# A change to a kernel

A Trainium2 kernel in raw Bass. Each change is traced through the code before it is run; then its result is given, and at the end why.

## The inputs

From the reference program:

~~~python
kernel_name = 'mk_macaron_d1_jaxref_r4_ecbefa'
_drawn_inputs = setup_inputs
def setup_inputs(seed: int=0):
    np.random.seed(seed)
    _w = jnp.asarray
    def _L0_attn_setup():
        import jax, jax.numpy as jnp
        import numpy as np
        EPS = 1.1920929e-07
        def _rms(x):
            return x * jax.lax.rsqrt(jnp.mean(x * x, axis=-1, keepdims=True) + EPS)
        key = jax.random.key(seed)
        k0, k1, k2, k3 = jax.random.split(key, 4)
        B, S, D, DFF = (4, 512, 512, 2048)
        x = jax.random.normal(k0, (B, S, D), dtype=jnp.float32)
        w_qkv = jax.random.normal(k1, (3 * D, D), dtype=jnp.float32) * 0.02
        w_swiglu = jax.random.normal(k2, (2 * DFF, D), dtype=jnp.float32) * 0.02
        w_out = jax.random.normal(k3, (D, DFF), dtype=jnp.float32) * 0.02
        return {'x': x, 'w_qkv': w_qkv, 'w_swiglu': w_swiglu, 'w_out': w_out}
    _L0_attn_in = _L0_attn_setup()
    def _L0_ffn_setup():
        import jax, jax.numpy as jnp
        import numpy as np
        K = 2
        SCALING = 16.0 / 16.0
        key = jax.random.key(seed)
        ks = jax.random.split(key, 7)
        B, T, D, O, E, R = (2, 1024, 512, 512, 8, 16)
        return {'x': jax.random.normal(ks[0], (B, T, D), dtype=jnp.float32), 'W': jax.random.normal(ks[1], (O, D), dtype=jnp.float32) * (1.0 / np.sqrt(D)), 'b': jax.random.normal(ks[2], (O,), dtype=jnp.float32) * 0.02, 'lora_A': jax.random.normal(ks[3], (E, R, D), dtype=jnp.float32) * (1.0 / np.sqrt(D)), 'lora_B': jax.random.normal(ks[4], (E, O, R), dtype=jnp.float32) * 0.02, 'gate_w': jax.random.normal(ks[5], (E, D), dtype=jnp.float32) * 0.02, 'gate_b': jax.random.normal(ks[6], (E,), dtype=jnp.float32) * 0.02}
    _L0_ffn_in = _L0_ffn_setup()
    _d = {'L0_attn_x': _L0_attn_in['x'], 'L0_attn_w_qkv': _L0_attn_in['w_qkv'], 'L0_attn_w_swiglu': _L0_attn_in['w_swiglu'], 'L0_attn_w_out': _L0_attn_in['w_out'], 'L0_ffn_W': _L0_ffn_in['W'], 'L0_ffn_b': _L0_ffn_in['b'], 'L0_ffn_lora_A': _L0_ffn_in['lora_A'], 'L0_ffn_lora_B': _L0_ffn_in['lora_B'], 'L0_ffn_gate_w': _L0_ffn_in['gate_w'], 'L0_ffn_gate_b': _L0_ffn_in['gate_b']}
    _x0 = _d['L0_attn_x']
    _d['L0_attn_x'] = jax.random.normal(jax.random.fold_in(jax.random.key(seed), 1), (4, 1024, 512), dtype=_x0.dtype)
    del _x0
    return _d
def setup_inputs(seed=0):
    import zlib
    import numpy as np
    out = dict(_drawn_inputs(seed))
    spreads = {}
    factors = {'L0_attn_w_qkv': 8.0,
     'L0_attn_w_swiglu': 8.0,
     'L0_attn_w_out': 8.0,
     'L0_ffn_b': 4.645,
     'L0_ffn_gate_b': 23.551}
    for name, (base, spread) in spreads.items():
        noise = np.random.default_rng([zlib.crc32(name.encode()), seed]).standard_normal(out[name].shape)
        drawn = base * np.exp(spread * noise) if base else spread * noise
        out[name] = jnp.asarray(drawn.astype(out[name].dtype))
    for name, factor in factors.items():
        out[name] = (out[name] * factor).astype(out[name].dtype)
    return out
~~~

## The kernel

This version passes the check below. Parts that the changes do not touch are left out, as marked.

~~~python
from contextlib import ExitStack
import numpy as np
import concourse.bass as bass
from concourse import mybir
from concourse.alu_op_type import AluOpType as ALU
F32 = mybir.dt.float32
F32R = mybir.dt.float32r
U32 = mybir.dt.uint32
ACT = mybir.ActivationFunctionType
P = 128
D = 512
KT = D // P
E, R = 8, 16
ER = E * R
AG = ER + E
DFF = 2048
NF = DFF // P
TOKENS = 4096
SEQ = 1024
CHUNK = 512
TPC = CHUNK // P
NCH = TOKENS // CHUNK
CPS = SEQ // CHUNK
LN_EPS = 1e-5
RMS_EPS = 1.1920929e-07
SUM_EPS = 1e-6
O_AG = 0
O_B = O_AG + KT * AG
O_W = O_B + D
O_K = O_W + KT * D
O_V = O_K + KT * D
O_Q = O_V + KT * D
RES = O_Q + KT * D
PIECES = 8
PIECE = RES // PIECES
assert PIECE * PIECES == RES and PIECES % 2 == 0
REC = 2 * D + D
PART = 512
SLOTS = {
    0: ["T1"], 2: ["AG1"], 3: ["SK", "LN3"], 4: ["TG1"], 5: ["T3"], 6: ["WB1"], 7: ["AG3"], 8: ["T2"],
    9: ["TG3"], 10: ["K"], 11: ["V"], 12: ["Q"], 13: ["TW", "LN1"], 14: ["TWV", "TE"], 15: ["WB3", "Y"],
}
STAGE1 = ("SK", "LN1", "T1", "AG1", "TG1", "WB1", "T2", "K", "V", "Q", "TW", "TWV", "TE", "Y")
STAGE3 = ("LN3", "T3", "AG3", "TG3", "WB3")
def chunk_items(with1, with3, first=False):
    for f in range(NF):
        t = f // TPC
        if f == 0:
            main = [[] if first else ["out_a"], [] if first else ["out_b"], ["gate"], ["up"]]
        elif f == 1 and first:
            main = [["gate"], ["out_a"], ["up"], ["out_b"]]
        else:
            main = [["gate"], ["out_a"], ["up"], ["out_b"]]
        for q in range(4):
            for name in main[q]:
                yield name, f, t
            if q < 3:
                yield f"split{q}", f, t
            for name in SLOTS.get(4 * (f % TPC) + q, ()):
                if (name in STAGE1 and with1) or (name in STAGE3 and with3) or (name == "SK" and t == 0):
                    yield name, f, t
def build_program(nc, x, resident, stream, half_bias, gate_bias, consts, out):
    with ExitStack() as ctx:
        def sb(name, shape, dt=F32):
            return ctx.enter_context(nc.sbuf_tensor(name, shape, dt))
        def bank(name):
            return ctx.enter_context(nc.psum_tensor(name, [P, 512], F32))
        def sem(name):
            return ctx.enter_context(nc.semaphore(name))
        res_hi, res_lo = sb("res_hi", [P, RES], F32R), sb("res_lo", [P, RES], F32R)
        raw = [sb(f"raw{i}", [P, REC]) for i in range(2)]
# ... lines 72 to 78 left out
        x0 = [sb(f"x0_{i}", [P, D]) for i in range(2)]
        x1 = sb("x1", [P, D])
# ... lines 81 to 83 left out
        w_tok, wv_tok, eq_tok = sb("w_tok", [P, D]), sb("wv_tok", [P, D]), sb("eq_tok", [P, D])
        cum_w, cum_wv, yf = sb("cum_w", [P, D]), sb("cum_wv", [P, D]), sb("yf", [P, D])
        carry_w, carry_wv = sb("carry_w", [P, KT]), sb("carry_wv", [P, KT])
# ... lines 87 to 89 left out
        norm = {k: sb(f"norm{k}", [P, D]) for k in (1, 2, 3)}
        xt_hi = {k: sb(f"xt_hi{k}", [P, D], F32R) for k in (1, 2, 3)}
        xt_lo = {k: sb(f"xt_lo{k}", [P, D], F32R) for k in (1, 2, 3)}
        bn6 = {k: sb(f"bn6_{k}", [P, 6]) for k in (1, 2, 3)}
        mv = {k: sb(f"mv{k}", [P, 2]) for k in (1, 2, 3)}
        ve = {k: sb(f"ve{k}", [P, 2]) for k in (1, 2, 3)}
        rs = {k: sb(f"rs{k}", [P, 2]) for k in (1, 2, 3)}
# ... lines 97 to 107 left out
        gt_hi = {k: sb(f"gt_hi{k}", [P, P], F32R) for k in (1, 3)}
        gt_lo = {k: sb(f"gt_lo{k}", [P, P], F32R) for k in (1, 3)}
# ... lines 110 to 113 left out
        bank_g, bank_u = bank("bank_g"), bank("bank_u")
        bank_o = [bank(f"bank_o{t}") for t in range(TPC)]
        bank_x = [bank("bank_x0"), bank("bank_x1")]
        BANK = {"T1": 0, "AG1": 0, "TG1": 0, "WB1": 0, "T2": 0, "K": 0, "V": 1, "Q": 0, "TW": 1,
                "TWV": 0, "TE": 1, "T3": 1, "AG3": 1, "TG3": 1, "WB3": 1}
        S = {}
        for name in (
            "const_loaded", "bias_ready", "const_ready", "res_hi_ready", "res_lo_ready",
# ... lines 122 to 136 left out
        raw_loaded = [sem("raw0_loaded"), sem("raw1_loaded")]
        x_loaded = [sem("x0_loaded"), sem("x1_loaded")]
        out_stored = [sem(f"out_stored{t}") for t in range(TPC)]
        def after(eng, name, count):
            if not (isinstance(count, int) and count <= 0):
                eng.wait_ge(S[name], count)
        def apart(eng):
            eng.nop(nofuse=True)
# ... lines 145 to 152 left out
            def end(self):
                assert self.done == self.per, (self.done, self.per)
        def f32(ap):
            return ap.bitcast(F32)
        def sp_load_record(sp, f, ring):
            sp.dma_start(raw[ring][:, :], stream[f % NF]).then_inc(raw_loaded[ring], 16)
        def sp_item(sp, name, f, t, c, last):
            j, m = c + 1, 4 * (c - 1) + t
            if name == "gate" and not (last and f == NF - 1):
                after(sp, "rec_hi_ready", 3 * (NF * c + f + 1))
                after(sp, "rec_lo_ready", 3 * (NF * c + f + 1))
                sp_load_record(sp, f + 2, f % 2)
            elif name == "T1":
                sp_load_x(sp, 4 * j + t, t)
            elif name == "WB3":
                sp_store(sp, m, t, (c - 1) if isinstance(c, int) else None, PAR[0])
        def sp_load_x(sp, n, t):
            after(sp, "x1_ready", n)
            sp.dma_start(x0[(t + 1) % 2][:, :], x[bass.ds((n + 1) * P, P), :]).then_inc(x_loaded[(t + 1) % 2], 16)
        PAR = [0]
# ... lines 173 to 190 left out
        def res_need(end):
            return -(-end // PIECE)
        def pe_item(pe, name, f, t, c, par):
# ... lines 194 to 221 left out
                               rec_hi[ring][:, 2 * D:REC], rec_lo[ring][:, 2 * D:REC], f == 1, f == 0)
                last.then_inc(S["out_done"], 1)
            elif name in STAGE1:
                pe_stage1(pe, name, n, m)
            elif name in STAGE3:
                pe_stage3(pe, name, n, m)
        def pe_stage1(pe, name, n, m):
            if name not in BANK:
                return
            b = bank_x[BANK[name]]
            if name == "T1":
                after(pe, "cumwv_ready", n)
                after(pe, "norm1", n + 1)
                pe_transpose4(pe, b, norm[1]).then_inc(S["t1_done"], 1)
            elif name == "AG1":
# ... lines 237 to 251 left out
            elif name == "K":
                pe.wait_ge(S["res_lo_ready"], res_need(O_V))
                after(pe, "xt_lo2", n + 1)
                pe_from_x(pe, 2, b[:, :], O_K, D).then_inc(S["k_done"], 1)
            elif name == "V":
                pe.wait_ge(S["res_lo_ready"], res_need(O_Q))
                after(pe, "den_ready", n)
# ... lines 259 to 274 left out
        def pe_stage3(pe, name, n, m):
            if name not in BANK:
                return
            b = bank_x[BANK[name]]
            den = n if not isinstance(n, int) else min(n, TPC * NCH)
            if name == "T3":
                after(pe, "den_ready", den)
                after(pe, "x3_ready", m)
                after(pe, "norm3", m + 1)
                pe_transpose4(pe, b, norm[3]).then_inc(S["t3_done"], 1)
            elif name == "AG3":
                after(pe, "xt_lo3", m + 1)
                pe_from_x(pe, 3, b[:, 0:AG], O_AG, AG).then_inc(S["ag3_done"], 1)
            elif name == "TG3":
                after(pe, "gated3", m + 1)
                pe.transpose(b[:, 0:P], gated[3][:, :], ident).then_inc(S["tg3_done"], 1)
            elif name == "WB3":
                if not (isinstance(n, int) and n >= TPC * NCH):
                    after(pe, "den_ready", n + 1)
                after(pe, "gt_lo3", m + 1)
                pe_from_x(pe, 3, b[:, :], O_W, D, stop=False)
                mm3(pe, b[:, :], gt_hi[3][:, :], gt_lo[3][:, :], res_hi[:, O_B:O_W], res_lo[:, O_B:O_W],
                    False, True).then_inc(S["wb3_done"], 1)
        def act_item(act, name, f, t, c, par):
# ... lines 299 to 301 left out
                after(act, "g_done", F + 1)
                after(act, "hlo_ready", F)
                act.activation(hid[:, :], bank_g[:, :], ACT.Tanh, scale=0.5).then_inc(S["tanh_ready"], 1)
            elif name == "up":
                after(act, "h_ready", F + 1)
                after(act, "out_done", 2 * (F - 1))
                act.activation(h_hi[ring][:, :], hid[:, :], ACT.Copy).then_inc(S["hhi_ready"], 1)
            elif name.startswith("split"):
                split_hi(act, int(name[-1]), 1 - ring, f + 1, F + 1, c)
            elif name in STAGE1:
                act_stage1(act, name, n, t, c, 1 - par)
            elif name in STAGE3:
                act_ffn(act, name, 3, m)
        def split_wait_ring(eng, part, F):
            if part == 0:
                after(eng, "g_done", F - 1)
            elif part == 1:
                after(eng, "u_done", F - 1)
            else:
                after(eng, "out_done", 2 * (F - 2))
        def raw_count(f, c):
            return 16 * (PIECES // 2 + NF // 2 * c + f // 2 + 1)
        def split_hi(act, part, ring, f, F, c):
            cols = slice(part * PART, (part + 1) * PART)
            if part == 0:
                act.wait_ge(raw_loaded[ring], raw_count(f, c))
            split_wait_ring(act, part, F)
            act.activation(rec_hi[ring][:, cols], raw[ring][:, cols], ACT.Copy).then_inc(S["rec_hi_ready"], 1)
        def act_ffn(act, name, k, n):
            if name == f"T{k}":
                after(act, f"t{k}_done", n + 1)
                after(act, f"wb{k}_done", n)
                act.activation(xt_hi[k][:, :], bank_x[BANK[name]][:, :], ACT.Copy).then_inc(S[f"xt_hi{k}"], 1)
            elif name == f"AG{k}":
                after(act, f"top{k}", n + 1)
                act.activation(ex[k][:, :], top[k][:, 0:1], ACT.Exp, bias=top[k][:, 1:2],
                               scale=-1.0).then_inc(S[f"ex{k}"], 1)
            elif name == f"TG{k}":
                after(act, f"tg{k}_done", n + 1)
                act.activation(gt_hi[k][:, :], bank_x[BANK[name]][:, 0:P], ACT.Copy).then_inc(S[f"gt_hi{k}"], 1)
        def act_stage1(act, name, n, t, c, par):
            act_ffn(act, name, 1, n)
            if name == "T2":
                after(act, "t2_done", n + 1)
                after(act, "q_done", n)
                act.activation(xt_hi[2][:, :], bank_x[0][:, :], ACT.Copy).then_inc(S["xt_hi2"], 1)
            elif name in ("K", "Q"):
                k = name.lower()
                dst, gone, ready, sign = ((w_tok, "tw_done", "w_ready", 1) if k == "k" else
                                          (eq_tok, "te_done", "eq_ready", -1))
                after(act, f"{k}_done", n + 1)
                after(act, gone, n)
                act.activation(dst[:, :], bank_x[BANK[name]][:, :], ACT.Square,
                               accum_out=qk_sum[k][:, :]).then_inc(S[f"{k}_sum"], 1)
                after(act, f"{k}_scale", n + 1)
                act.activation(dst[:, :], bank_x[BANK[name]][:, :], ACT.Exp,
                               scale=(qk_r["k"] if sign > 0 else q_neg)[:, 0:1]).then_inc(S[ready], 1)
            elif name == "Y":
                after(act, "yf_ready", n + 1)
                after(act, "u_done", NF * c)
                act.activation(y_hi[par][:, :, t * P:(t + 1) * P], yf[:, :].rearrange("p (k m) -> p k m", k=KT),
                               ACT.Copy).then_inc(S["yhi_ready"], 1)
        def dve_item(dve, name, f, t, c, par):
            n, m, F = 4 * (c + 1) + t, 4 * (c - 1) + t, NF * c + f
            ring = f % 2
            if name == "gate":
                after(dve, "tanh_ready", F + 1)
                o = Order(dve, "h_order", 1, F)
                o(dve.scalar_tensor_tensor(out=hid[:, :], in0=hid[:, :], scalar=1.0, in1=bank_g[:, :],
                                           op0=ALU.add, op1=ALU.mult))
                o.end()
            elif name == "up":
                after(dve, "u_done", F + 1)
                dve.tensor_tensor(hid[:, :], hid[:, :], bank_u[:, :], ALU.mult).then_inc(S["h_ready"], 1)
                after(dve, "hhi_ready", F + 1)
                dve.tensor_tensor(h_lo[ring][:, :], hid[:, :], f32(h_hi[ring][:, :]),
                                  ALU.subtract).then_inc(S["hlo_ready"], 1)
            elif name in ("out_a", "out_b"):
# ... lines 380 to 386 left out
            elif name.startswith("split"):
                split_lo(dve, int(name[-1]), 1 - ring, F + 1)
            elif name in STAGE1:
                dve_stage1(dve, name, n, t, c, 1 - par)
            elif name in STAGE3:
                dve_stage3(dve, name, m, t, 1 - par)
        def split_lo(dve, part, ring, F):
            cols = slice(part * PART, (part + 1) * PART)
            after(dve, "rec_hi_ready", 3 * F + part + 1)
            split_wait_ring(dve, part, F)
            dve.tensor_tensor(rec_lo[ring][:, cols], raw[ring][:, cols], f32(rec_hi[ring][:, cols]),
                              ALU.subtract).then_inc(S["rec_lo_ready"], 1)
        def dve_ffn(dve, name, k, n):
            if name == f"T{k}":
                after(dve, f"xt_hi{k}", n + 1)
                dve.tensor_tensor(xt_lo[k][:, :], bank_x[BANK[name]][:, :], f32(xt_hi[k][:, :]),
                                  ALU.subtract).then_inc(S[f"xt_lo{k}"], 1)
            elif name == f"AG{k}":
                b = bank_x[BANK[name]]
                o = Order(dve, f"gate{k}_order", 8, n)
                after(dve, f"ag{k}_done", n + 1)
                o(dve.tensor_tensor(lg[k][:, :], b[:, ER:AG], gbias[:, :], ALU.add))
# ... lines 409 to 427 left out
                                  ALU.mult).then_inc(S[f"gated{k}"], 1)
            elif name == f"TG{k}":
                after(dve, f"gt_hi{k}", n + 1)
                dve.tensor_tensor(gt_lo[k][:, :], bank_x[BANK[name]][:, 0:P], f32(gt_hi[k][:, :]),
                                  ALU.subtract).then_inc(S[f"gt_lo{k}"], 1)
        def dve_ln1(dve, n, t):
            o = Order(dve, "ln1_order", 1, n)
            dve.wait_ge(x_loaded[t % 2], XCOUNT(n, t))
            o(dve.bn_stats(bn6[1][:, :], x0[t % 2][:, :]))
            apart(dve)
            dve.bn_aggr(mv[1][:, :], bn6[1][:, :]).then_inc(S["stats1"], 1)
            after(dve, "rstd1", n + 1)
            after(dve, "t1_done", n)
            dve.tensor_scalar(norm[1][:, :], x0[t % 2][:, :], mv[1][:, 0:1], rs[1][:, 0:1],
                              ALU.subtract, ALU.mult).then_inc(S["norm1"], 1)
        def XCOUNT(n, t):
            return 8 * (n - t % 2) + 16
        def dve_stage1(dve, name, n, t, c, par):
            j = c + 1
            if name == "LN1":
                dve_ln1(dve, n + 1, (t + 1) % TPC)
            dve_ffn(dve, name, 1, n)
            if name == "WB1":
                o = Order(dve, "ln2_order", 1, n)
                after(dve, "wb1_done", n + 1)
                after(dve, "resid1", n + 1)
                dve.scalar_tensor_tensor(out=x1[:, :], in0=bank_x[0][:, :], scalar=0.5, in1=x0[t % 2][:, :],
                                         op0=ALU.mult, op1=ALU.add).then_inc(S["x1_ready"], 1)
                after(dve, "x1_ready", n + 1)
                o(dve.bn_stats(bn6[2][:, :], x1[:, :]))
                apart(dve)
                dve.bn_aggr(mv[2][:, :], bn6[2][:, :]).then_inc(S["stats2"], 1)
                after(dve, "rstd2", n + 1)
                after(dve, "t2_done", n)
                dve.tensor_scalar(norm[2][:, :], x1[:, :], mv[2][:, 0:1], rs[2][:, 1:2],
                                  ALU.subtract, ALU.mult).then_inc(S["norm2"], 1)
                o.end()
            elif name == "SK":
                chunk, par_s, t_s = (j, par, t - 1) if t else (c, 1 - par, TPC - 1)
                if not (isinstance(chunk, int) and chunk < 2):
                    dve.wait_ge(out_stored[t_s], 16 * (chunk - 1))
                dve.tensor_scalar(skip[par_s][t_s][:, :], x1[:, :], skip_ab[:, 0:1], skip_ab[:, 1:2],
                                  ALU.mult, ALU.subtract).then_inc(S["skip_ready"], 1)
            elif name == "T2":
                after(dve, "xt_hi2", n + 1)
                dve.tensor_tensor(xt_lo[2][:, :], bank_x[0][:, :], f32(xt_hi[2][:, :]),
                                  ALU.subtract).then_inc(S["xt_lo2"], 1)
            elif name == "V":
                after(dve, "v_done", n + 1)
                after(dve, "w_ready", n + 1)
                after(dve, "twv_done", n)
                dve.tensor_tensor(wv_tok[:, :], w_tok[:, :], bank_x[1][:, :], ALU.mult).then_inc(S["wv_ready"], 1)
            elif name == "TW":
                after(dve, "tw_done", n + 1)
                dve_scan(dve, n, 0, cum_w, carry_w, bank_x[1], SUM_EPS, t == 0 and par % CPS == 0, "cumw_ready")
            elif name == "TE":
                after(dve, "te_done", n + 1)
                o = Order(dve, "y_order", 1, n)
                dve.scalar_tensor_tensor(out=yf[:, :], in0=bank_x[1][:, :], scalar=1.0, in1=cum_w[:, :],
                                         op0=ALU.add, op1=ALU.mult).then_inc(S["den_ready"], 1)
                after(dve, "den_ready", n + 1)
                o(dve.reciprocal(yf[:, :], yf[:, :]))
                after(dve, "twv_done", n + 1)
                dve_scan(dve, n, 1, cum_wv, carry_wv, bank_x[0], 0.0, t == 0 and par % CPS == 0, "cumwv_ready")
                dve.tensor_tensor(yf[:, :], yf[:, :], cum_wv[:, :], ALU.mult).then_inc(S["yf_ready"], 1)
                o.end()
            elif name == "Y":
# ... lines 495 to 497 left out
        def dve_scan(dve, n, which, cum, carry, b, start, fresh, ready):
            for kt in range(KT):
                cols = slice(kt * P, (kt + 1) * P)
                last = dve.tensor_tensor_scan(cum[:, cols], ones, b[:, cols],
                                              start if fresh else carry[:, kt:kt + 1], ALU.mult, ALU.add)
            last.then_inc(S[ready], 1)
            dve.wait_ge(S[ready], n + 1)
            dve.tensor_copy(carry[:, :].unsqueeze(2),
                            cum[:, :].rearrange("p (k m) -> p k m", k=KT)[:, :, P - 1:P]).then_inc(S["sum_order"], 1)
            dve.wait_ge(S["sum_order"], 2 * n + which + 1)
        def dve_stage3(dve, name, m, t, par):
            sk = skip[par][t]
            if name == "LN3":
                o = Order(dve, "ln3_order", 1, m)
                after(dve, "x2_ready", m + 1)
                o(dve.bn_stats(bn6[3][:, :], sk[:, :]))
                apart(dve)
                dve.bn_aggr(mv[3][:, :], bn6[3][:, :]).then_inc(S["stats3"], 1)
                after(dve, "rstd3", m + 1)
                after(dve, "t3_done", m)
                dve.tensor_scalar(norm[3][:, :], sk[:, :], mv[3][:, 0:1], rs[3][:, 0:1],
                                  ALU.subtract, ALU.mult).then_inc(S["norm3"], 1)
            dve_ffn(dve, name, 3, m)
            if name == "WB3":
                after(dve, "wb3_done", m + 1)
                after(dve, "resid3", m + 1)
                dve.scalar_tensor_tensor(out=sk[:, :], in0=bank_x[1][:, :], scalar=0.5, in1=sk[:, :],
                                         op0=ALU.mult, op1=ALU.add).then_inc(S["x3_ready"], 1)
        def pool_item(pool, name, f, t, c, par):
            n, m = 4 * (c + 1) + t, 4 * (c - 1) + t
            if name in STAGE1:
                pool_stage1(pool, name, n, t)
            elif name == "LN3":
                pool_rstd(pool, 3, m)
            elif name == "T3":
                after(pool, "norm3", m + 1)
                sk = skip[1 - par][t]
                pool.tensor_tensor(sk[:, :], sk[:, :], bias_raw[:, :], ALU.add).then_inc(S["resid3"], 1)
        def pool_rstd(pool, k, n):
            o = Order(pool, f"pool{k}_order", 1, n)
            after(pool, f"stats{k}", n + 1)
            apart(pool)
            o(pool.tensor_scalar(ve[k][:, 0:1], mv[k][:, 1:2], LN_EPS, 1.0, ALU.add, ALU.mult))
            pool.tensor_tensor(rs[k][:, 0:1], ve[k][:, 0:1], minus_half[:, 0:1], ALU.pow).then_inc(S[f"rstd{k}"], 1)
        def pool_stage1(pool, name, n, t):
            if name == "LN1":
                pool_rstd(pool, 1, n + 1)
            elif name == "T1":
                after(pool, "norm1", n + 1)
# ... lines 547 to 559 left out
                pool.tensor_tensor(skip_ab[:, 1:2], rs[2][:, 0:1], mv[2][:, 0:1], ALU.mult).then_inc(S["rstd2"], 1)
# ... lines 561 to 574 left out
                        .then_inc(S["q_scale"], 1)
                o.end()
        def whole(eng, item, fori):
            for t in range(TPC):
                if t:
                    item(eng, "SK", -1, t, -1, 1)
                for name in ("T1", "AG1", "TG1", "WB1", "T2", "K", "V", "Q", "TW", "TWV", "TE", "Y", "LN1"):
                    item(eng, name, -1, t, -1, 1)
            if item is act_item or item is dve_item:
                for part in range(3):
                    item(eng, f"split{part}", -1, TPC - 1, 0, 1)
# ... lines 586 to 595 left out
            for name in ("out_a", "out_b"):
                item(eng, name, 0, 0, NCH, 0)
            for t in range(TPC):
                for name in ("LN3", "T3", "AG3", "TG3", "WB3"):
                    item(eng, name, 0, t, NCH, 0)
        block = ctx.enter_context(nc.Block())
        @block.sync
        def _(sp):
            def item(sp, name, f, t, c, par):
                PAR[0] = 1 - par
                sp_item(sp, name, f, t, c, isinstance(c, int) and c == NCH - 1)
            sp.dma_start(x0[0][:, :], x[0:P, :]).then_inc(x_loaded[0], 16)
            sp.dma_start(const[:, :], consts).then_inc(S["const_loaded"], 16)
            sp.dma_start(bias_raw[:, :], half_bias).then_inc(S["const_loaded"], 16)
            sp.dma_start(gbias[:, :], gate_bias).then_inc(S["const_loaded"], 16)
            for i in range(PIECES):
                after(sp, "res_hi_ready", i - 1)
                after(sp, "res_lo_ready", i - 1)
                sp.dma_start(raw[i % 2][:, 0:PIECE], resident[i]).then_inc(raw_loaded[i % 2], 16)
            for i in range(2):
                after(sp, "res_hi_ready", PIECES - 1 + i)
                after(sp, "res_lo_ready", PIECES - 1 + i)
                sp_load_record(sp, i, i)
            whole(sp, item, sp.Fori)
            for t in range(TPC):
                sp.wait_ge(out_stored[t], 16 * NCH)
        @block.gpsimd
        def _(pool):
            pool.memset(minus_half[:, :], -0.5).then_inc(S["const_ready"], 1)
            pool.wait_ge(S["const_ready"], 1)
            pool.wait_ge(S["bias_ready"], 1)
            pool_rstd(pool, 1, 0)
            whole(pool, pool_item, pool.Fori)
        @block.scalar
        def _(act):
            for i in range(PIECES):
                cols = slice(i * PIECE, (i + 1) * PIECE)
                act.wait_ge(raw_loaded[i % 2], 16 * (i // 2 + 1))
                act.activation(res_hi[:, cols], raw[i % 2][:, 0:PIECE], ACT.Copy).then_inc(S["res_hi_ready"], 1)
            whole(act, act_item, act.Fori)
        @block.vector
        def _(dve):
            dve.wait_ge(S["const_loaded"], 48)
            dve.tensor_scalar(bias_raw[:, :], bias_raw[:, :], 0.5, None, ALU.mult).then_inc(S["bias_ready"], 1)
            dve_ln1(dve, 0, 0)
            for i in range(PIECES):
                cols = slice(i * PIECE, (i + 1) * PIECE)
                after(dve, "res_hi_ready", i + 1)
                dve.tensor_tensor(res_lo[:, cols], raw[i % 2][:, 0:PIECE], f32(res_hi[:, cols]),
                                  ALU.subtract).then_inc(S["res_lo_ready"], 1)
            whole(dve, dve_item, dve.Fori)
        @block.tensor
        def _(pe):
            pe.wait_ge(S["const_loaded"], 48)
            whole(pe, pe_item, pe.Fori)
def kernel(L0_attn_x, L0_attn_w_qkv, L0_attn_w_swiglu, L0_attn_w_out, L0_ffn_W, L0_ffn_b, L0_ffn_lora_A,
# ... lines 652 to 665 left out
    up, gate = arr(L0_attn_w_swiglu)[:DFF], arr(L0_attn_w_swiglu)[DFF:]
# ... lines 667 to 670 left out
    arrays = {
# ... lines 672 to 676 left out
        "consts": np.concatenate([np.eye(P, dtype=np.float32), np.ones((P, P), np.float32),
                                  np.tile(np.arange(E, dtype=np.float32), (P, 1))], 1),
    }
    nc = bacc.Bacc("TRN2", target_bir_lowering=False, num_devices=1, dynamic_dma_scratch_size=8192)
    args = [nc.dram_tensor(name, a.shape, F32, kind="ExternalInput").ap() for name, a in arrays.items()]
    out = nc.dram_tensor("out_rows", (TOKENS, D), F32, kind="ExternalOutput").ap()
# ... lines 683 to 686 left out
~~~

## The check

Each version is built for the chip and then run in the instruction-level simulator with its race detector on. The run must end, and the outputs must be finite and agree with the reference within bounds. A version can fail by a data race, a semaphore race, a deadlock, NaN or inf, wrong values, a read of memory that it has not written, or a refusal by the build. The simulator fills memory that was never written with NaN and refuses most reads of bytes that still belong to an earlier tile.

## Change 1, to the kernel above

~~~diff
--- before.py
+++ after.py
@@ -37,28 +37,32 @@
 REC = 2 * D + D
 PART = 512
 SLOTS = {
-    0: ["T1"], 2: ["AG1"], 3: ["SK", "LN3"], 4: ["TG1"], 5: ["T3"], 6: ["WB1"], 7: ["AG3"], 8: ["T2"],
-    9: ["TG3"], 10: ["K"], 11: ["V"], 12: ["Q"], 13: ["TW", "LN1"], 14: ["TWV", "TE"], 15: ["WB3", "Y"],
+    0: ["T1"], 2: ["AG1"], 3: ["SK", "LN3a"], 4: ["TG1", "LN3b"], 5: ["T3"], 6: ["WB1"], 7: ["LN2b", "AG3"],
+    8: ["T2"], 9: ["TG3"], 10: ["K"], 11: ["V"], 12: ["Q"], 13: ["TW", "LN1a"], 14: ["TWV", "TE"],
+    15: ["LN1b", "Y", "WB3"],
 }
-STAGE1 = ("SK", "LN1", "T1", "AG1", "TG1", "WB1", "T2", "K", "V", "Q", "TW", "TWV", "TE", "Y")
-STAGE3 = ("LN3", "T3", "AG3", "TG3", "WB3")
+STAGE1 = ("SK", "LN1a", "LN1b", "T1", "AG1", "TG1", "WB1", "LN2b", "T2", "K", "V", "Q", "TW", "TWV", "TE",
+          "RA", "RB", "Y")
+STAGE3 = ("LN3a", "LN3b", "T3", "AG3", "TG3", "WB3")
 def chunk_items(with1, with3, first=False):
+    def slot(f, q):
+        for name in SLOTS.get(4 * (f % TPC) + q, ()):
+            if (name in STAGE1 and with1) or (name in STAGE3 and with3) or (name == "SK" and f == 0):
+                yield name
     for f in range(NF):
-        t = f // TPC
         if f == 0:
-            main = [[] if first else ["out_a"], [] if first else ["out_b"], ["gate"], ["up"]]
-        elif f == 1 and first:
-            main = [["gate"], ["out_a"], ["up"], ["out_b"]]
+            order = ([] if first else ["out_a"]) + [*slot(f, 0)] + ([] if first else ["out_b"]) + [*slot(f, 1)]
+            order += ["split0", "gate", *slot(f, 2), "act_gate", "split1", "up", *slot(f, 3),
+                      "act_up", "split2", "low"]
         else:
-            main = [["gate"], ["out_a"], ["up"], ["out_b"]]
-        for q in range(4):
-            for name in main[q]:
-                yield name, f, t
-            if q < 3:
-                yield f"split{q}", f, t
-            for name in SLOTS.get(4 * (f % TPC) + q, ()):
-                if (name in STAGE1 and with1) or (name in STAGE3 and with3) or (name == "SK" and t == 0):
-                    yield name, f, t
+            order = ["gate", "act_gate", *slot(f, 0), "split0", "out_a", *slot(f, 1), "split1", "up", *slot(f, 2)]
+            if f % TPC == TPC - 1 and with1:
+                order += ["act_up", "RA", "low", "RB", "split2"]
+            else:
+                order += ["act_up", "split2", "low"]
+            order += ["out_b", *slot(f, 3)]
+        for name in order:
+            yield name, f, f // TPC
 def build_program(nc, x, resident, stream, half_bias, gate_bias, consts, out):
     with ExitStack() as ctx:
         def sb(name, shape, dt=F32):
@@ -114,8 +118,13 @@
         bank_g, bank_u = bank("bank_g"), bank("bank_u")
         bank_o = [bank(f"bank_o{t}") for t in range(TPC)]
         bank_x = [bank("bank_x0"), bank("bank_x1")]
-        BANK = {"T1": 0, "AG1": 0, "TG1": 0, "WB1": 0, "T2": 0, "K": 0, "V": 1, "Q": 0, "TW": 1,
-                "TWV": 0, "TE": 1, "T3": 1, "AG3": 1, "TG3": 1, "WB3": 1}
+        x0_, x1_ = bank_x
+        BANK = {"T1": x0_, "AG1": x0_, "TG1": x0_, "WB1": x0_, "T2": x0_, "K": x0_, "V": x1_, "Q": x0_,
+                "TW": x1_, "TWV": x0_, "TE": x1_, "T3": x1_, "AG3": x1_, "TG3": x1_, "WB3": x1_}
+        EARLY = dict(BANK, T1=bank_o[0], AG1=bank_o[1], TG1=bank_o[2], WB1=bank_o[3], T2=bank_g, K=bank_u,
+                     TW=bank_g, TWV=bank_u)
+        def side_bank(name, f):
+            return (EARLY if f < 0 else BANK)[name]
         S = {}
         for name in (
             "const_loaded", "bias_ready", "const_ready", "res_hi_ready", "res_lo_ready",
@@ -162,7 +171,7 @@
                 after(sp, "rec_hi_ready", 3 * (NF * c + f + 1))
                 after(sp, "rec_lo_ready", 3 * (NF * c + f + 1))
                 sp_load_record(sp, f + 2, f % 2)
-            elif name == "T1":
+            elif name == "T1" and not (f < 0 and t == 0):
                 sp_load_x(sp, 4 * j + t, t)
             elif name == "WB3":
                 sp_store(sp, m, t, (c - 1) if isinstance(c, int) else None, PAR[0])
@@ -222,15 +231,16 @@
                                rec_hi[ring][:, 2 * D:REC], rec_lo[ring][:, 2 * D:REC], f == 1, f == 0)
                 last.then_inc(S["out_done"], 1)
             elif name in STAGE1:
-                pe_stage1(pe, name, n, m)
+                pe_stage1(pe, name, n, m, f)
             elif name in STAGE3:
                 pe_stage3(pe, name, n, m)
-        def pe_stage1(pe, name, n, m):
+        def pe_stage1(pe, name, n, m, f):
             if name not in BANK:
                 return
-            b = bank_x[BANK[name]]
+            b = side_bank(name, f)
             if name == "T1":
-                after(pe, "cumwv_ready", n)
+                if f >= 0:
+                    after(pe, "cumwv_ready", n)
                 after(pe, "norm1", n + 1)
                 pe_transpose4(pe, b, norm[1]).then_inc(S["t1_done"], 1)
             elif name == "AG1":
@@ -252,6 +262,7 @@
             elif name == "K":
                 pe.wait_ge(S["res_lo_ready"], res_need(O_V))
                 after(pe, "xt_lo2", n + 1)
+                after(pe, "cumwv_ready", n)
                 pe_from_x(pe, 2, b[:, :], O_K, D).then_inc(S["k_done"], 1)
             elif name == "V":
                 pe.wait_ge(S["res_lo_ready"], res_need(O_Q))
@@ -275,7 +286,7 @@
         def pe_stage3(pe, name, n, m):
             if name not in BANK:
                 return
-            b = bank_x[BANK[name]]
+            b = BANK[name]
             den = n if not isinstance(n, int) else min(n, TPC * NCH)
             if name == "T3":
                 after(pe, "den_ready", den)
@@ -302,16 +313,21 @@
                 after(act, "g_done", F + 1)
                 after(act, "hlo_ready", F)
                 act.activation(hid[:, :], bank_g[:, :], ACT.Tanh, scale=0.5).then_inc(S["tanh_ready"], 1)
-            elif name == "up":
+            elif name == "act_up":
                 after(act, "h_ready", F + 1)
                 after(act, "out_done", 2 * (F - 1))
                 act.activation(h_hi[ring][:, :], hid[:, :], ACT.Copy).then_inc(S["hhi_ready"], 1)
             elif name.startswith("split"):
                 split_hi(act, int(name[-1]), 1 - ring, f + 1, F + 1, c)
             elif name in STAGE1:
-                act_stage1(act, name, n, t, c, 1 - par)
+                act_stage1(act, name, n, t, c, 1 - par, f)
             elif name in STAGE3:
-                act_ffn(act, name, 3, m)
+                act_ffn(act, name, 3, m, f)
+            elif name.startswith("res"):
+                i = int(name[3:])
+                cols = slice(i * PIECE, (i + 1) * PIECE)
+                act.wait_ge(raw_loaded[i % 2], 16 * (i // 2 + 1))
+                act.activation(res_hi[:, cols], raw[i % 2][:, 0:PIECE], ACT.Copy).then_inc(S["res_hi_ready"], 1)
         def split_wait_ring(eng, part, F):
             if part == 0:
                 after(eng, "g_done", F - 1)
@@ -327,34 +343,34 @@
                 act.wait_ge(raw_loaded[ring], raw_count(f, c))
             split_wait_ring(act, part, F)
             act.activation(rec_hi[ring][:, cols], raw[ring][:, cols], ACT.Copy).then_inc(S["rec_hi_ready"], 1)
-        def act_ffn(act, name, k, n):
+        def act_ffn(act, name, k, n, f):
             if name == f"T{k}":
                 after(act, f"t{k}_done", n + 1)
                 after(act, f"wb{k}_done", n)
-                act.activation(xt_hi[k][:, :], bank_x[BANK[name]][:, :], ACT.Copy).then_inc(S[f"xt_hi{k}"], 1)
+                act.activation(xt_hi[k][:, :], side_bank(name, f)[:, :], ACT.Copy).then_inc(S[f"xt_hi{k}"], 1)
             elif name == f"AG{k}":
                 after(act, f"top{k}", n + 1)
                 act.activation(ex[k][:, :], top[k][:, 0:1], ACT.Exp, bias=top[k][:, 1:2],
                                scale=-1.0).then_inc(S[f"ex{k}"], 1)
             elif name == f"TG{k}":
                 after(act, f"tg{k}_done", n + 1)
-                act.activation(gt_hi[k][:, :], bank_x[BANK[name]][:, 0:P], ACT.Copy).then_inc(S[f"gt_hi{k}"], 1)
-        def act_stage1(act, name, n, t, c, par):
-            act_ffn(act, name, 1, n)
+                act.activation(gt_hi[k][:, :], side_bank(name, f)[:, 0:P], ACT.Copy).then_inc(S[f"gt_hi{k}"], 1)
+        def act_stage1(act, name, n, t, c, par, f):
+            act_ffn(act, name, 1, n, f)
             if name == "T2":
                 after(act, "t2_done", n + 1)
                 after(act, "q_done", n)
-                act.activation(xt_hi[2][:, :], bank_x[0][:, :], ACT.Copy).then_inc(S["xt_hi2"], 1)
+                act.activation(xt_hi[2][:, :], side_bank(name, f)[:, :], ACT.Copy).then_inc(S["xt_hi2"], 1)
             elif name in ("K", "Q"):
                 k = name.lower()
                 dst, gone, ready, sign = ((w_tok, "tw_done", "w_ready", 1) if k == "k" else
                                           (eq_tok, "te_done", "eq_ready", -1))
                 after(act, f"{k}_done", n + 1)
                 after(act, gone, n)
-                act.activation(dst[:, :], bank_x[BANK[name]][:, :], ACT.Square,
+                act.activation(dst[:, :], side_bank(name, f)[:, :], ACT.Square,
                                accum_out=qk_sum[k][:, :]).then_inc(S[f"{k}_sum"], 1)
                 after(act, f"{k}_scale", n + 1)
-                act.activation(dst[:, :], bank_x[BANK[name]][:, :], ACT.Exp,
+                act.activation(dst[:, :], side_bank(name, f)[:, :], ACT.Exp,
                                scale=(qk_r["k"] if sign > 0 else q_neg)[:, 0:1]).then_inc(S[ready], 1)
             elif name == "Y":
                 after(act, "yf_ready", n + 1)
@@ -364,15 +380,16 @@
         def dve_item(dve, name, f, t, c, par):
             n, m, F = 4 * (c + 1) + t, 4 * (c - 1) + t, NF * c + f
             ring = f % 2
-            if name == "gate":
+            if name == "act_gate":
                 after(dve, "tanh_ready", F + 1)
                 o = Order(dve, "h_order", 1, F)
                 o(dve.scalar_tensor_tensor(out=hid[:, :], in0=hid[:, :], scalar=1.0, in1=bank_g[:, :],
                                            op0=ALU.add, op1=ALU.mult))
                 o.end()
-            elif name == "up":
+            elif name == "act_up":
                 after(dve, "u_done", F + 1)
                 dve.tensor_tensor(hid[:, :], hid[:, :], bank_u[:, :], ALU.mult).then_inc(S["h_ready"], 1)
+            elif name == "low":
                 after(dve, "hhi_ready", F + 1)
                 dve.tensor_tensor(h_lo[ring][:, :], hid[:, :], f32(h_hi[ring][:, :]),
                                   ALU.subtract).then_inc(S["hlo_ready"], 1)
@@ -387,22 +404,28 @@
             elif name.startswith("split"):
                 split_lo(dve, int(name[-1]), 1 - ring, F + 1)
             elif name in STAGE1:
-                dve_stage1(dve, name, n, t, c, 1 - par)
+                dve_stage1(dve, name, n, t, c, 1 - par, f)
             elif name in STAGE3:
-                dve_stage3(dve, name, m, t, 1 - par)
+                dve_stage3(dve, name, m, t, 1 - par, f)
+            elif name.startswith("res"):
+                i = int(name[3:])
+                cols = slice(i * PIECE, (i + 1) * PIECE)
+                after(dve, "res_hi_ready", i + 1)
+                dve.tensor_tensor(res_lo[:, cols], raw[i % 2][:, 0:PIECE], f32(res_hi[:, cols]),
+                                  ALU.subtract).then_inc(S["res_lo_ready"], 1)
         def split_lo(dve, part, ring, F):
             cols = slice(part * PART, (part + 1) * PART)
             after(dve, "rec_hi_ready", 3 * F + part + 1)
             split_wait_ring(dve, part, F)
             dve.tensor_tensor(rec_lo[ring][:, cols], raw[ring][:, cols], f32(rec_hi[ring][:, cols]),
                               ALU.subtract).then_inc(S["rec_lo_ready"], 1)
-        def dve_ffn(dve, name, k, n):
+        def dve_ffn(dve, name, k, n, f):
             if name == f"T{k}":
                 after(dve, f"xt_hi{k}", n + 1)
-                dve.tensor_tensor(xt_lo[k][:, :], bank_x[BANK[name]][:, :], f32(xt_hi[k][:, :]),
+                dve.tensor_tensor(xt_lo[k][:, :], side_bank(name, f)[:, :], f32(xt_hi[k][:, :]),
                                   ALU.subtract).then_inc(S[f"xt_lo{k}"], 1)
             elif name == f"AG{k}":
-                b = bank_x[BANK[name]]
+                b = side_bank(name, f)
                 o = Order(dve, f"gate{k}_order", 8, n)
                 after(dve, f"ag{k}_done", n + 1)
                 o(dve.tensor_tensor(lg[k][:, :], b[:, ER:AG], gbias[:, :], ALU.add))
@@ -428,40 +451,39 @@
                                   ALU.mult).then_inc(S[f"gated{k}"], 1)
             elif name == f"TG{k}":
                 after(dve, f"gt_hi{k}", n + 1)
-                dve.tensor_tensor(gt_lo[k][:, :], bank_x[BANK[name]][:, 0:P], f32(gt_hi[k][:, :]),
+                dve.tensor_tensor(gt_lo[k][:, :], side_bank(name, f)[:, 0:P], f32(gt_hi[k][:, :]),
                                   ALU.subtract).then_inc(S[f"gt_lo{k}"], 1)
-        def dve_ln1(dve, n, t):
-            o = Order(dve, "ln1_order", 1, n)
-            dve.wait_ge(x_loaded[t % 2], XCOUNT(n, t))
-            o(dve.bn_stats(bn6[1][:, :], x0[t % 2][:, :]))
+        def dve_stats(dve, k, n, src):
+            o = Order(dve, f"ln{k}_order", 1, n)
+            o(dve.bn_stats(bn6[k][:, :], src))
             apart(dve)
-            dve.bn_aggr(mv[1][:, :], bn6[1][:, :]).then_inc(S["stats1"], 1)
-            after(dve, "rstd1", n + 1)
-            after(dve, "t1_done", n)
-            dve.tensor_scalar(norm[1][:, :], x0[t % 2][:, :], mv[1][:, 0:1], rs[1][:, 0:1],
-                              ALU.subtract, ALU.mult).then_inc(S["norm1"], 1)
+            dve.bn_aggr(mv[k][:, :], bn6[k][:, :]).then_inc(S[f"stats{k}"], 1)
+        def dve_norm(dve, k, n, src):
+            after(dve, f"rstd{k}", n + 1)
+            after(dve, f"t{k}_done", n)
+            col = 1 if k == 2 else 0
+            dve.tensor_scalar(norm[k][:, :], src, mv[k][:, 0:1], rs[k][:, col:col + 1],
+                              ALU.subtract, ALU.mult).then_inc(S[f"norm{k}"], 1)
         def XCOUNT(n, t):
             return 8 * (n - t % 2) + 16
-        def dve_stage1(dve, name, n, t, c, par):
+        def dve_stage1(dve, name, n, t, c, par, f):
             j = c + 1
-            if name == "LN1":
-                dve_ln1(dve, n + 1, (t + 1) % TPC)
-            dve_ffn(dve, name, 1, n)
+            x_next = x0[(t + 1) % 2][:, :]
+            dve_ffn(dve, name, 1, n, f)
+            if name == "LN1a":
+                dve.wait_ge(x_loaded[(t + 1) % 2], XCOUNT(n + 1, t + 1))
+                dve_stats(dve, 1, n + 1, x_next)
+            elif name == "LN1b":
+                dve_norm(dve, 1, n + 1, x_next)
             if name == "WB1":
-                o = Order(dve, "ln2_order", 1, n)
                 after(dve, "wb1_done", n + 1)
                 after(dve, "resid1", n + 1)
-                dve.scalar_tensor_tensor(out=x1[:, :], in0=bank_x[0][:, :], scalar=0.5, in1=x0[t % 2][:, :],
+                dve.scalar_tensor_tensor(out=x1[:, :], in0=side_bank(name, f)[:, :], scalar=0.5, in1=x0[t % 2][:, :],
                                          op0=ALU.mult, op1=ALU.add).then_inc(S["x1_ready"], 1)
                 after(dve, "x1_ready", n + 1)
-                o(dve.bn_stats(bn6[2][:, :], x1[:, :]))
-                apart(dve)
-                dve.bn_aggr(mv[2][:, :], bn6[2][:, :]).then_inc(S["stats2"], 1)
-                after(dve, "rstd2", n + 1)
-                after(dve, "t2_done", n)
-                dve.tensor_scalar(norm[2][:, :], x1[:, :], mv[2][:, 0:1], rs[2][:, 1:2],
-                                  ALU.subtract, ALU.mult).then_inc(S["norm2"], 1)
-                o.end()
+                dve_stats(dve, 2, n, x1[:, :])
+            elif name == "LN2b":
+                dve_norm(dve, 2, n, x1[:, :])
             elif name == "SK":
                 chunk, par_s, t_s = (j, par, t - 1) if t else (c, 1 - par, TPC - 1)
                 if not (isinstance(chunk, int) and chunk < 2):
@@ -470,25 +492,28 @@
                                   ALU.mult, ALU.subtract).then_inc(S["skip_ready"], 1)
             elif name == "T2":
                 after(dve, "xt_hi2", n + 1)
-                dve.tensor_tensor(xt_lo[2][:, :], bank_x[0][:, :], f32(xt_hi[2][:, :]),
+                dve.tensor_tensor(xt_lo[2][:, :], side_bank(name, f)[:, :], f32(xt_hi[2][:, :]),
                                   ALU.subtract).then_inc(S["xt_lo2"], 1)
             elif name == "V":
                 after(dve, "v_done", n + 1)
                 after(dve, "w_ready", n + 1)
                 after(dve, "twv_done", n)
-                dve.tensor_tensor(wv_tok[:, :], w_tok[:, :], bank_x[1][:, :], ALU.mult).then_inc(S["wv_ready"], 1)
+                dve.tensor_tensor(wv_tok[:, :], w_tok[:, :], side_bank(name, f)[:, :], ALU.mult).then_inc(S["wv_ready"], 1)
             elif name == "TW":
                 after(dve, "tw_done", n + 1)
-                dve_scan(dve, n, 0, cum_w, carry_w, bank_x[1], SUM_EPS, t == 0 and par % CPS == 0, "cumw_ready")
+                dve_scan(dve, n, 0, cum_w, carry_w, side_bank(name, f), SUM_EPS, t == 0 and par % CPS == 0, "cumw_ready")
             elif name == "TE":
                 after(dve, "te_done", n + 1)
+                dve.scalar_tensor_tensor(out=yf[:, :], in0=side_bank(name, f)[:, :], scalar=1.0, in1=cum_w[:, :],
+                                         op0=ALU.add, op1=ALU.mult).then_inc(S["den_ready"], 1)
+            elif name == "RA":
+                after(dve, "den_ready", n + 1)
+                dve.reciprocal(yf[:, 0:D // 2], yf[:, 0:D // 2])
+            elif name == "RB":
                 o = Order(dve, "y_order", 1, n)
-                dve.scalar_tensor_tensor(out=yf[:, :], in0=bank_x[1][:, :], scalar=1.0, in1=cum_w[:, :],
-                                         op0=ALU.add, op1=ALU.mult).then_inc(S["den_ready"], 1)
-                after(dve, "den_ready", n + 1)
-                o(dve.reciprocal(yf[:, :], yf[:, :]))
-                after(dve, "twv_done", n + 1)
-                dve_scan(dve, n, 1, cum_wv, carry_wv, bank_x[0], 0.0, t == 0 and par % CPS == 0, "cumwv_ready")
+                o(dve.reciprocal(yf[:, D // 2:D], yf[:, D // 2:D]))
+                dve_scan(dve, n, 1, cum_wv, carry_wv, side_bank("TWV", f), 0.0, t == 0 and par % CPS == 0,
+                         "cumwv_ready")
                 dve.tensor_tensor(yf[:, :], yf[:, :], cum_wv[:, :], ALU.mult).then_inc(S["yf_ready"], 1)
                 o.end()
             elif name == "Y":
@@ -505,29 +530,24 @@
             dve.tensor_copy(carry[:, :].unsqueeze(2),
                             cum[:, :].rearrange("p (k m) -> p k m", k=KT)[:, :, P - 1:P]).then_inc(S["sum_order"], 1)
             dve.wait_ge(S["sum_order"], 2 * n + which + 1)
-        def dve_stage3(dve, name, m, t, par):
+        def dve_stage3(dve, name, m, t, par, f):
             sk = skip[par][t]
-            if name == "LN3":
-                o = Order(dve, "ln3_order", 1, m)
+            if name == "LN3a":
                 after(dve, "x2_ready", m + 1)
-                o(dve.bn_stats(bn6[3][:, :], sk[:, :]))
-                apart(dve)
-                dve.bn_aggr(mv[3][:, :], bn6[3][:, :]).then_inc(S["stats3"], 1)
-                after(dve, "rstd3", m + 1)
-                after(dve, "t3_done", m)
-                dve.tensor_scalar(norm[3][:, :], sk[:, :], mv[3][:, 0:1], rs[3][:, 0:1],
-                                  ALU.subtract, ALU.mult).then_inc(S["norm3"], 1)
-            dve_ffn(dve, name, 3, m)
+                dve_stats(dve, 3, m, sk[:, :])
+            elif name == "LN3b":
+                dve_norm(dve, 3, m, sk[:, :])
+            dve_ffn(dve, name, 3, m, f)
             if name == "WB3":
                 after(dve, "wb3_done", m + 1)
                 after(dve, "resid3", m + 1)
-                dve.scalar_tensor_tensor(out=sk[:, :], in0=bank_x[1][:, :], scalar=0.5, in1=sk[:, :],
+                dve.scalar_tensor_tensor(out=sk[:, :], in0=BANK[name][:, :], scalar=0.5, in1=sk[:, :],
                                          op0=ALU.mult, op1=ALU.add).then_inc(S["x3_ready"], 1)
         def pool_item(pool, name, f, t, c, par):
             n, m = 4 * (c + 1) + t, 4 * (c - 1) + t
             if name in STAGE1:
                 pool_stage1(pool, name, n, t)
-            elif name == "LN3":
+            elif name == "LN3a":
                 pool_rstd(pool, 3, m)
             elif name == "T3":
                 after(pool, "norm3", m + 1)
@@ -540,7 +560,7 @@
             o(pool.tensor_scalar(ve[k][:, 0:1], mv[k][:, 1:2], LN_EPS, 1.0, ALU.add, ALU.mult))
             pool.tensor_tensor(rs[k][:, 0:1], ve[k][:, 0:1], minus_half[:, 0:1], ALU.pow).then_inc(S[f"rstd{k}"], 1)
         def pool_stage1(pool, name, n, t):
-            if name == "LN1":
+            if name == "LN1a":
                 pool_rstd(pool, 1, n + 1)
             elif name == "T1":
                 after(pool, "norm1", n + 1)
@@ -575,11 +595,15 @@
                         .then_inc(S["q_scale"], 1)
                 o.end()
         def whole(eng, item, fori):
+            for name in ("res0", "T1", "res1", "AG1", "LN1a", "res2", "TG1", "LN1b", "res3", "WB1", "res4",
+                         "LN2b", "res5", "res6", "res7"):
+                item(eng, name, -1, 0, -1, 1)
             for t in range(TPC):
-                if t:
-                    item(eng, "SK", -1, t, -1, 1)
-                for name in ("T1", "AG1", "TG1", "WB1", "T2", "K", "V", "Q", "TW", "TWV", "TE", "Y", "LN1"):
-                    item(eng, name, -1, t, -1, 1)
+                for name, ahead in (("T2", 0), ("SK", 1), ("T1", 1), ("K", 0), ("AG1", 1), ("LN1a", 1), ("V", 0),
+                                    ("Q", 0), ("TG1", 1), ("LN1b", 1), ("TW", 0), ("WB1", 1), ("TWV", 0),
+                                    ("TE", 0), ("LN2b", 1), ("RA", 0), ("RB", 0), ("Y", 0)):
+                    if t + ahead < TPC:
+                        item(eng, name, -1, t + ahead, -1, 1)
             if item is act_item or item is dve_item:
                 for part in range(3):
                     item(eng, f"split{part}", -1, TPC - 1, 0, 1)
@@ -596,7 +620,7 @@
             for name in ("out_a", "out_b"):
                 item(eng, name, 0, 0, NCH, 0)
             for t in range(TPC):
-                for name in ("LN3", "T3", "AG3", "TG3", "WB3"):
+                for name in ("LN3a", "LN3b", "T3", "AG3", "TG3", "WB3"):
                     item(eng, name, 0, t, NCH, 0)
         block = ctx.enter_context(nc.Block())
         @block.sync
@@ -608,6 +632,7 @@
             sp.dma_start(const[:, :], consts).then_inc(S["const_loaded"], 16)
             sp.dma_start(bias_raw[:, :], half_bias).then_inc(S["const_loaded"], 16)
             sp.dma_start(gbias[:, :], gate_bias).then_inc(S["const_loaded"], 16)
+            sp_load_x(sp, 0, 0)
             for i in range(PIECES):
                 after(sp, "res_hi_ready", i - 1)
                 after(sp, "res_lo_ready", i - 1)
@@ -628,21 +653,14 @@
             whole(pool, pool_item, pool.Fori)
         @block.scalar
         def _(act):
-            for i in range(PIECES):
-                cols = slice(i * PIECE, (i + 1) * PIECE)
-                act.wait_ge(raw_loaded[i % 2], 16 * (i // 2 + 1))
-                act.activation(res_hi[:, cols], raw[i % 2][:, 0:PIECE], ACT.Copy).then_inc(S["res_hi_ready"], 1)
             whole(act, act_item, act.Fori)
         @block.vector
         def _(dve):
             dve.wait_ge(S["const_loaded"], 48)
             dve.tensor_scalar(bias_raw[:, :], bias_raw[:, :], 0.5, None, ALU.mult).then_inc(S["bias_ready"], 1)
-            dve_ln1(dve, 0, 0)
-            for i in range(PIECES):
-                cols = slice(i * PIECE, (i + 1) * PIECE)
-                after(dve, "res_hi_ready", i + 1)
-                dve.tensor_tensor(res_lo[:, cols], raw[i % 2][:, 0:PIECE], f32(res_hi[:, cols]),
-                                  ALU.subtract).then_inc(S["res_lo_ready"], 1)
+            dve.wait_ge(x_loaded[0], 16)
+            dve_stats(dve, 1, 0, x0[0][:, :])
+            dve_norm(dve, 1, 0, x0[0][:, :])
             whole(dve, dve_item, dve.Fori)
         @block.tensor
         def _(pe):
~~~

### Trace

1. The diff, hunk by hunk.
 - `SLOTS`, `STAGE1`, `STAGE3`: LN1 and LN3 split into a/b, LN2b, RA and RB added, slot 15 reordered.
 - `chunk_items`: new order per f; `act_gate`, `act_up` and `low` added.
 - `BANK` now holds tensors; `EARLY` sends prologue items to bank_o0..3, bank_g and bank_u through `side_bank`.
 - SP: T1 skips its load at f<0, t==0; one load moves ahead of the pieces.
 - PE: T1 waits `cumwv_ready` only for f>=0; K gains that wait.
 - ACT and DVE: up and gate split, `res{i}` items, `side_bank` reads.
 - DVE: `dve_stats`/`dve_norm`; TE split into TE, RA, RB; `after(dve, "twv_done", n + 1)` dropped.
 - Pool: rstd moves to LN1a/LN3a.
 - `whole`: interleaved prologue. ACT and DVE preambles shortened.
 Partly left out: `__call__`, `kernel`, `act_item`, `dve_item`, `dve_ffn`, `dve_stage1`, `pe_item`, `pe_stage1`, `pe_transpose4`, `pe_from_x`, `pool_stage1`, `sp_store`, `whole`. They are not guessed at.

2. Does every item name reach a handler? `act_up`, `low`, `act_gate` match DVE branches, and `gate`/`act_up` match ACT. RA and RB are in STAGE1; PE returns on `if name not in BANK`. `res3` is in neither stage list and is caught by `startswith("res")` on ACT and DVE. The visible SP and Pool code has no branch for it. Closed.

3. Pieces. RES = 544+512+4*2048 = 9248, PIECE = 1156. AG1's columns end at 544 (piece 1), WB1's at O_K = 3104 (3 pieces), K's at 5152 (5), V's at 7200 (7), Q's at 9248 (8). DVE produces res0 before T1, res1 before AG1, res2 before TG1, res3 before WB1, and all eight before T2. A PE wait on exactly these counts can be met. SP piece i needs `res_hi_ready` i-1: piece 2 needs 1, given by res0. ACT res2 comes after T1 and AG1, which depend on norm1, token 0, Pool and already loaded pieces. No cycle.

4. x0 loads. `sp_load_x(sp, 0, 0)` waits on nothing and fills x0[1]; x_loaded[1] becomes 16. LN1a at t=0 waits XCOUNT(1,1) = 16. At T1 t=1 SP waits x1_ready 1 and fills x0[0]; XCOUNT(2,2) = 32. x1_ready 1 comes from WB1(0) in the head. t=2 gives x1_ready 2 and x_loaded[1] = 32, against XCOUNT(3,3) = 32. t=3 loads token 4 into x0[0] after x1_ready 3; XCOUNT(4,4) = 48, the third load. The counts agree, and each overwrite follows `x1_ready`, which follows norm1 and resid1 of the old tile.

5. Split layer norms. Can bn_aggr of n+1 overwrite mv while Pool reads it? `dve_norm` waits `rstd{k}` n+1, the increment of Pool's last reader or of a Pool instruction after it (for k=2 the printed `skip_ab[:, 1:2]` instruction). Next stats come after it on DVE. norm[k] is overwritten after `t{k}_done`. LN2b reads x1 before the next WB1; SK also precedes that WB1, in the prologue (SK(t+1), then WB1(t+1)) and in the slots (3, then 6). Closed.

6. Early banks, PE overwriting each. bank_o0: T1(1) over T1(0)'s xt_lo1 read; that product is an operand of AG1(0) and WB1(0), issued earlier on PE. bank_o1: TG1 needs gated1. bank_o2: WB1 needs both halves of gt. The exact stage-1 waits are unseen, though those operands demand them. bank_o3: WB1(1) follows T2(0), whose source norm2 follows x1.
 bank_g: T2, then TW, then T2(t+1). T2's readers end at `after(pe, "xt_lo2", n + 1)` in K. TW(t)'s reader is the scan; T2(t+1) transposes norm2, written by LN2b(t+1), which DVE issues after TW(t)'s scan and its `wait_ge(S[ready])`. Ordered.
 bank_u: K, then TWV. wv_tok needs w_tok, so the ACT reads precede TWV. K(t+1) over TWV(t)'s scan: the new `after(pe, "cumwv_ready", n)` closes it. That same wait protects w_tok from ACT's K(t+1) while DVE V(t) reads it, since the scan follows V(t) on DVE.

7. Hand-over to the main loop. The first gate writes bank_g and the first outs write bank_o. The gate's moving data y_hi/y_lo are finished by Y(3), after RB(3) and every early bank read on DVE. ACT's early reads feed those DVE results. bank_x0 at T1 n=4 has cumwv_ready 4. Closed as far as the gate's operands force the wait.

8. The removed `twv_done` wait. RB scans TWV's bank. DVE has waited `te_done` n+1 in TE. PE issues TWV before TE, in slot 14 and in the prologue. The Trainium skill's TensorE page says MATMULs start and complete in program order, so the last TE transpose's increment covers TWV. `pe_transpose4(...).then_inc` leans on the same completion order. The suspected PSUM race does not hold.

9. RA without an increment. TE writes yf with `den_ready`; RA waits `den_ready` n+1. RB's reciprocal on the other half goes through Order(y_order, 1, n), and the final multiply reads both halves. DVE is a strict FIFO; RA precedes RB's signalled instruction, as three unsignalled scans precede `last.then_inc(S[ready], 1)`. The later scan's `wait_ge(S[ready], n + 1)` and the `sum_order` wait also stand between. `y_order` has one call and per=1, so `o.end()` holds. `sum_order` goes 2n+1 at TW and 2n+2 at RB; no TW(t+1) comes before RB(t).

10. Prologue deadlock, t=0. PE: T2(0), T1(1), K(0), AG1(1), V(0), Q(0), TG1(1), TW(0), WB1(1), TWV(0), TE(0). ACT K(0) needs Pool K(0); Pool has T1(1) before it, satisfied by norm1 = 2 from the head's LN1b. DVE AG1(1) needs ex1, after ACT's K(0). DVE LN1a(1) needs SP only; Pool's LN1a(1) then frees Pool Q(0) for ACT Q(0). DVE TG1(1) comes after V(0), which precedes Q(0) on PE. LN2b(1) needs rstd2 = 2 from Pool's WB1(1), stats2 given. No cycle. The last trip, t=3, runs only the ahead=0 items, leaving norm1 = 5, as before.

11. Main loop. At f>=1: tanh, act_gate, slots, up, act_up, low. hid is written by act_gate, then act_up, and low waits hhi_ready F+1, which implies h_ready F+1. The next tanh waits `hlo_ready` F+1. PE out_a at f+1 needs low and split2 of f, both issued before. At f=0, split0 precedes gate: it needs g_done F and a record loaded at the gate of F-1, both earlier. At f%4==3: TWV, TE, act_up, RA, low, RB, split2, out_b, LN1b, Y, WB3. WB3 on PE needs den_ready n+1 from TE, earlier. LN3a at slot 3 and LN3b at slot 4 share t = f//4, so they share the skip tile. LN3b precedes T3 at slot 5, where Pool waits norm3. LN2b at slot 7 precedes T2 at 8.

12. The tail (c=NCH) runs LN3a, LN3b, T3, AG3, TG3, WB3 with f=0, so `side_bank` gives BANK and matches `b = BANK[name]` on PE. The last with1-false chunk skips RA/RB and keeps SK by `f == 0`, the same trip as the old `t == 0`.

13. Weighing. The riskiest new access is T2(t+1) into bank_g while TW(t) is scanned; norm2 ordering closes it. Next is RB's TWV read, closed by `te_done`. No visible step yields a fault; what remains is unseen PE waits. The forecast is that the version passes.

Verdict before the run: it passes the check (chance of passing: 83 in 100).

### Result

The version passed the check.

## Why change 1 passed

A near version deadlocked:

~~~text
DeadlockException: Deadlock detected!
simulate(): machine quiescent with 7 timeline(s) still parked — deadlock:
  Core 0: DVE waits for ACT, ACT waits for PE, PE waits for DVE.
  The program has branches, so an instruction said to be still to come may never run.
  Core 0: DVE is stuck at I-4098 (TensorTensor, kernel.py:424): xt_hi1 (Sem119) is 1 and must be >= 2. ACT I-1810 (Activation, kernel.py:349) would add 1, but comes 1 instruction after I-1809, where ACT is stuck; 22 more instructions would add to it.
[cut]
~~~

From that version to this one:

~~~diff
--- before.py
+++ after.py
@@ -240,5 +240,6 @@
             b = side_bank(name, f)
             if name == "T1":
-                after(pe, "cumwv_ready", n)
+                if f >= 0:
+                    after(pe, "cumwv_ready", n)
                 after(pe, "norm1", n + 1)
                 pe_transpose4(pe, b, norm[1]).then_inc(S["t1_done"], 1)
~~~

The place that could most easily have broken is the reordered prologue. `whole` now issues `("T1", 1)` before `("RB", 0)`, and RB holds the scan that raises `cumwv_ready`. PE's T1 for token 1 must not wait for that scan, and `if f >= 0:` removes the wait there.

The near version kept `after(pe, "cumwv_ready", n)` unconditional. With n = 1, PE needs RB(0) on DVE. DVE is at the T1(1) item, where `xt_hi1` "is 1 and must be >= 2". ACT I-1810, the `xt_hi1` producer, comes after I-1809, likely the `t1_done` wait for PE. The message's ring, DVE on ACT, ACT on PE, PE on DVE, is this one.

Dropping the wait costs no protection. In the prologue T1 writes `bank_o[0]` and TWV uses `bank_u`. The bank TWV shares is rewritten by K, which gained `after(pe, "cumwv_ready", n)`; K(1) comes after RB(0), so that wait can be met. For f >= 0, T1 and TWV share `bank_x0`. The wait stays, and RB of the previous token is issued before the next T1.

The rule comes from the code and the message: an in-order queue must not wait for an increment that its partner issues only after needing an instruction behind that wait in the queue.

On a chip. No chip run of this version is shown, and a pass in the simulator leaves that open.

The trace in hindsight. Step 10 decided it: it lists PE's order T2(0), T1(1), K(0) and finds no cycle. Step 6 closed the bank side, with K's new wait covering TWV's scan. The guard on T1 appears only in step 1; no step asks what the unguarded wait would do. Step 10 lists T1(1) in PE's order but never places RB(0), which `whole` puts after it. The pass settles, for the simulator, the doubts of steps 6 to 9: early banks, hand-over, removed `twv_done` wait, RA without an increment. Steps 6 and 7 rested partly on left-out PE waits and operands, and step 6 said the former were unseen.

To carry over. When a prologue is interleaved so that the next token's item moves ahead of the current token's last item, check each wait carried by the moved item against where its increment is now issued. If the wait is dropped there, find which later instruction reuses the bank and what orders it.
